# A change to a kernel

A Trainium2 kernel in Tile for eight cores. Each change is traced through the code before it is run; then its result is given, and at the end why.

## The inputs

From the reference program:

~~~python
kernel_name = 'mk_adj_ffn_d1_adj_r2_8df035'
_drawn_inputs = setup_float32
def setup_float32(seed: int=0):
    np.random.seed(seed)
    _w = jnp.asarray
    def _rec_inputs():
        import jax
        import jax.numpy as jnp
        _gk = jax.random.key(0)
        x = 4.136e-05 + 0.9999 * jax.random.normal(jax.random.fold_in(_gk, 1), (4096, 256), jnp.float32)
        _a = jax.random.bernoulli(jax.random.fold_in(_gk, 2), 0.000488281, (4096, 4096))
        _a = jnp.logical_or(_a, jnp.swapaxes(_a, -1, -2))
        _a = jnp.logical_or(_a, jnp.eye(4096, dtype=bool))
        _af = _a.astype(jnp.float32)
        adj = _af
        return (x, adj)
    x, adj = _rec_inputs()
    def _L0_gnn_setup():
        import jax, jax.numpy as jnp
        import numpy as np
        N = 8192
        D_IN = 256
        D_OUT = 256
        AVG_DEG = 32.0
        key = jax.random.key(0)
        k1, k2, k3, k4 = jax.random.split(key, 4)
        p = AVG_DEG / N
        adjacency = (jax.random.uniform(k1, (N, N)) < p).astype(jnp.float32)
        adjacency = jnp.maximum(adjacency, adjacency.T)
        node_degree = jnp.sum(adjacency, axis=1, keepdims=True) + 1.0
        x = jax.random.normal(k2, (N, D_IN), dtype=jnp.float32)
        W = jax.random.normal(k3, (D_IN, D_OUT), dtype=jnp.float32) * (1.0 / np.sqrt(D_IN))
        b = jax.random.normal(k4, (D_OUT,), dtype=jnp.float32) * 0.01
        return {'x': x, 'adjacency': adjacency, 'node_degree': node_degree, 'W': W, 'b': b}
    _L0_gnn_all = _L0_gnn_setup()
    _L0_gnn_in = {k: v for k, v in _L0_gnn_all.items() if k in ('W', 'b')}
    del _L0_gnn_all
    def _L0_ffn_setup():
        import jax, jax.numpy as jnp
        import numpy as np
        IN_DIM = 256
        HID = 512
        E = 16
        TOPK = 2
        key = jax.random.key(0)
        ks = jax.random.split(key, 8)
        s = 0.02
        x = jax.random.normal(ks[0], (4, 1024, IN_DIM), dtype=jnp.float32)
        Wr = jax.random.normal(ks[1], (IN_DIM, E), dtype=jnp.float32) * s
        br = jnp.zeros((E,), dtype=jnp.float32)
        W1 = jax.random.normal(ks[2], (E, IN_DIM, HID), dtype=jnp.float32) * s
        b1 = jnp.zeros((E, HID), dtype=jnp.float32)
        W2 = jax.random.normal(ks[3], (E, HID, IN_DIM), dtype=jnp.float32) * s
        b2 = jnp.zeros((E, IN_DIM), dtype=jnp.float32)
        return {'x': x, 'Wr': Wr, 'br': br, 'W1': W1, 'b1': b1, 'W2': W2, 'b2': b2}
    _L0_ffn_all = _L0_ffn_setup()
    _L0_ffn_in = {k: v for k, v in _L0_ffn_all.items() if k in ('Wr', 'br', 'W1', 'b1', 'W2', 'b2')}
    del _L0_ffn_all
    return {'x': x, 'adj': adj, 'L0_gnn_W': _L0_gnn_in['W'], 'L0_gnn_b': _L0_gnn_in['b'], 'L0_ffn_Wr': _L0_ffn_in['Wr'], 'L0_ffn_br': _L0_ffn_in['br'], 'L0_ffn_W1': _L0_ffn_in['W1'], 'L0_ffn_b1': _L0_ffn_in['b1'], 'L0_ffn_W2': _L0_ffn_in['W2'], 'L0_ffn_b2': _L0_ffn_in['b2']}
def setup_float32(seed=0):
    import zlib
    import numpy as np
    out = dict(_drawn_inputs(seed))
    spreads = {'L0_ffn_br': (0.0, 0.287), 'L0_ffn_b1': (0.0, 0.8), 'L0_ffn_b2': (0.0, 0.272)}
    factors = {'L0_gnn_b': 8.0}
    for name, (base, spread) in spreads.items():
        noise = np.random.default_rng([zlib.crc32(name.encode()), seed]).standard_normal(out[name].shape)
        drawn = base * np.exp(spread * noise) if base else spread * noise
        out[name] = jnp.asarray(drawn.astype(out[name].dtype))
    for name, factor in factors.items():
        out[name] = (out[name] * factor).astype(out[name].dtype)
    return out
def setup_inputs():
    return {k: jnp.asarray(v).astype(jnp.bfloat16) for k, v in setup_float32(0).items()}
~~~

## The kernel

This version passes the check below. Lines that stand in the diff are not repeated here, as marked.

~~~python
import concourse.bass as bass
import concourse.tile as tile
from concourse import mybir
from concourse.masks import make_identity
from concourse.libnrt import PhysicalAddress, get_dma_mask_from_physical, logical_to_physical_core_id
ALU = mybir.AluOpType
ACTF = mybir.ActivationFunctionType
BF = mybir.dt.bfloat16
FP16 = mybir.dt.float16
F32 = mybir.dt.float32
I32 = mybir.dt.int32
U32 = mybir.dt.uint32
U16 = mybir.dt.uint16
AX = mybir.AxisListType
PSUM = bass.MemoryType.PSUM
RG = [list(range(8))]
def input_shard_spec():
    s = ("core_a", "core_b", "hbm")
    return {"adj": (s, None)}
def kernel(tc, ins, outs):
    nc = tc.nc
    x, adj = ins["x"], ins["adj"]
    W, b = ins["L0_gnn_W"], ins["L0_gnn_b"]
    Wr, br = ins["L0_ffn_Wr"], ins["L0_ffn_br"]
    W1, b1, W2, b2 = ins["L0_ffn_W1"], ins["L0_ffn_b1"], ins["L0_ffn_W2"], ins["L0_ffn_b2"]
    out = outs[0]
    V, S, G, T = nc.vector, nc.scalar, nc.gpsimd, nc.tensor
# ... lines 28 to 33 stand in the diff
        W1sb = [sb.tile([128, 2, 512], BF, name=f"W1_{e}") for e in range(16)]
        W2sb = [sb.tile([128, 4, 256], BF, name=f"W2_{e}") for e in range(16)]
        Wsb = sb.tile([128, 2, 256], BF, name="Wsb")
        Wrsb = sb.tile([128, 2, 16], BF, name="Wrsb")
        bbc = sb.tile([128, 256], BF, name="bbc")
        brbc = sb.tile([128, 16], BF, name="brbc")
        b1sb = sb.tile([16, 512], BF, name="b1sb")
        b2sb = sb.tile([16, 256], BF, name="b2sb")
        nc.scalar.dma_start(out=Wsb[:], in_=W[:, :].rearrange("(r p) d -> p r d", p=128))
        nc.scalar.dma_start(out=Wrsb[:], in_=Wr[:, :].rearrange("(r p) e -> p r e", p=128))
        nc.scalar.dma_start(out=bbc[:], in_=b[:].partition_broadcast(128))
        nc.scalar.dma_start(out=brbc[:], in_=br[:].partition_broadcast(128))
        nc.scalar.dma_start(out=b1sb[:], in_=b1[:, :])
        nc.scalar.dma_start(out=b2sb[:], in_=b2[:, :])
        ident = sb.tile([128, 128], BF, name="ident")
        make_identity(nc, ident[:])
        ones = sb.tile([128, 128], BF, name="ones")
        V.memset(ones[:], 1.0)
        zeros = sb.tile([128, 512], BF, name="zeros")
        V.memset(zeros[:], 0.0)
        epst = sb.tile([128, 1], F32, name="epst")
        V.memset(epst[:], 1e-5)
        sq0 = sb.tile([128, 1], F32, name="sq0")
        S.activation(sq0[:], epst[:], ACTF.Sqrt)
        tri = sb.tile([128, 128], BF, name="tri")
        G.affine_select(out=tri[:], in_=ones[:], compare_op=ALU.is_gt, fill=0.0, base=0,
                        pattern=[[1, 128]], channel_multiplier=-1)
        def iota(shape, dt, pattern, base=0, cm=0, nm=""):
            t = sb.tile(shape, dt, name=nm)
            G.iota(t[:], pattern=pattern, base=base, channel_multiplier=cm, allow_small_or_imprecise_dtypes=True)
# ... lines 64 to 92 stand in the diff
            sd = wk.tile([128, n], F32, name="sd" + nm)
            rs = wk.tile([128, n], F32, name="rs" + nm, bufs=4)
            nmr = wk.tile([128, n], F32, name="nmr" + nm, bufs=4)
            S.activation(sd[:], mv[:, :, 1], ACTF.Sqrt, bias=epst[:], scale=1.0)
            V.reciprocal(rs[:], sd[:])
            V.scalar_tensor_tensor(nmr[:], mv[:, :, 0], -1.0, rs[:], op0=ALU.mult, op1=ALU.mult)
            return rs, nmr
# ... lines 100 to 105 stand in the diff
                nc.sync.dma_start(out=xr[:, c * 4:(c + 1) * 4, :],
                                  in_=x[c * 512:(c + 1) * 512, :].rearrange("(t p) d -> p t d", p=128))
            def ldA(it, c):
                nc.sync.dma_start_transpose(out=AT[it][:, c * 16:(c + 1) * 16, :],
                                            in_=adj[it * 128:(it + 1) * 128, c * 2048:(c + 1) * 2048])
            for c in range(4):
                ldx(c)
            ldA(0, 0)
            ldA(1, 0)
            ldx(4)
            ldx(5)
            ldA(2, 0)
            ldx(6)
            ldx(7)
# ... lines 120 to 125 stand in the diff
            degp = pp.tile([128, 4], F32, name="x")
            T.matmul(degp[:], zeros[:, 0:128], zeros[:, 0:4], start=True, stop=False, skip_group_check=True)
            wu = pp.tile([128, 512], F32, name="tp")
            for c in range(4):
                for k in range(4 if c < 3 else 12):
                    T.matmul(wu[:], zeros[:, 0:128], xr[:, c * 4:c * 4 + 2, :].rearrange("p t d -> p (t d)"), start=True, stop=True)
            def ln1(src, dst, n, stats, engs):
                mv = wk.tile([128, n, 2], F32, name="mv", bufs=4)
                for k in range(n):
                    if stats[k] == "S":
                        jk = wk.tile([128, 256], BF, name="jk")
                        e2 = wk.tile([128, 2], F32, name="e2")
                        S.activation(jk[:], src[:, k, :], ACTF.Square, scale=0.0625, accum_out=e2[:, 0:1])
                        S.activation(jk[:], src[:, k, :], ACTF.Identity, scale=1.0 / 256, accum_out=mv[:, k, 0:1])
                        V.tensor_tensor(e2[:, 1:2], mv[:, k, 0:1], mv[:, k, 0:1], op=ALU.mult)
                        V.tensor_tensor(mv[:, k, 1:2], e2[:, 0:1], e2[:, 1:2], op=ALU.subtract)
                        continue
                    st = wk.tile([128, 6], F32, name="st", bufs=4)
                    V.bn_stats(st[:], src[:, k, :])
                    V.bn_aggr(mv[:, k, :], st[:])
                rs, nmr = ln_coef(mv, n, "a")
                for k in range(n):
                    if engs[k] == "S":
                        S.activation(dst[:, k, :], src[:, k, :], ACTF.Identity, bias=nmr[:, k:k + 1], scale=rs[:, k:k + 1])
                    elif engs[k] == "G":
                        G.tensor_scalar(dst[:, k, :], src[:, k, :], rs[:, k:k + 1], nmr[:, k:k + 1], op0=ALU.mult, op1=ALU.add)
                    else:
                        V.tensor_scalar(dst[:, k, :], src[:, k, :], rs[:, k:k + 1], nmr[:, k:k + 1], op0=ALU.mult, op1=ALU.add)
            ln1(xo, xno, 4, "VVVV", "VVSS")
            for c in range(8):
                ln1(xr[:, c * 4:(c + 1) * 4, :], xn[:, c * 4:(c + 1) * 4, :], 4, "SVVV", "SGGV")
            def pre(it):
                xoT = pp.tile([128, 2, 128], BF, name="sm", bufs=2)
                for d in range(2):
                    T.transpose(xoT[:, d, :], xno[:, it, d * 128:(d + 1) * 128], ident[:])
                xoTs = wk.tile([128, 2, 128], BF, name="xoTs")
                S.copy(xoTs[:], xoT[:])
                zw = pp.tile([128, 256], F32, name="zp", bufs=2)
                for d in range(2):
                    T.matmul(zw[:], xoTs[:, d, :], Wsb[:, d, :], start=d == 0, stop=d == 1)
                V.tensor_tensor(zb[:, it, :], zw[:], bbc[:], op=ALU.add)
            plt = [pp.tile([128, 2, 2, 128], F32, name="pl", bufs=2) for _ in range(2)]
            for i in range(2):
                T.matmul(plt[i][:].rearrange("p a b c -> p (a b c)"), zeros[:, 0:128], zeros[:], start=True, stop=False,
                         skip_group_check=True)
            def agg(it, c):
                pl = plt[it // 2][:, it % 2, :, :]
                nz = fr.tile([128, 16, 128], BF, name="nz", bufs=2)
                V.tensor_scalar(nz[:], AT[it][:, c * 16:(c + 1) * 16, :], 0.0, None, op0=ALU.not_equal)
                for k in range(16):
                    jt = c * 16 + k
                    for d in range(2):
                        T.matmul(pl[:, d, :], xn[:, jt, d * 128:(d + 1) * 128], AT[it][:, jt, :], start=False,
                                 stop=c == 1 and k == 15, skip_group_check=True)
                    T.matmul(degp[:, it:it + 1], nz[:, k, :], ones[:, 0:1], start=False, stop=c == 1 and k == 15,
                             skip_group_check=True)
                if c == 0:
                    for d in range(2):
                        T.matmul(pl[:, d, :], xno[:, it, d * 128:(d + 1) * 128], ident[:], start=False, stop=False,
                                 skip_group_check=True)
                return pl
            def after(inst, prev):
                tc.add_manual_dep(inst.ins, prev.ins.name,
                                  mybir.DependencyInfo(mybir.DependencyClass.NoSync, mybir.DependencyReason.DATA),
                                  reason="order")
            marks = {}
            def keep_warm(n, prev):
                for _ in range(n):
                    after(T.matmul(acc[0][:, 0, :], zeros[:, 0:128], zeros[:, 0:256], start=True, stop=True,
                                   skip_group_check=True), prev)
            def post(it, pl):
                plT = wk.tile([128, 2, 128], BF, name="plT")
                S.copy(plT[:], pl[:])
                zp = pp.tile([128, 256], F32, name="zp", bufs=2)
                for d in range(2):
                    zi = T.matmul(zp[:], plT[:, d, :], Wsb[:, d, :], start=d == 0, stop=d == 1)
                if it == 3:
                    keep_warm(12, zi)
                    keep_warm(8, marks["rk2"])
                dg = wk.tile([128, 1], F32, name="dg")
                V.tensor_scalar(dg[:], degp[:, it:it + 1], 1.0, None, op0=ALU.max)
                V.reciprocal(dinv[:, it:it + 1], dg[:])
                z = wk.tile([128, 256], F32, name="z")
                V.scalar_tensor_tensor(z[:], zp[:], dinv[:, it:it + 1], zb[:, it, :], op0=ALU.mult, op1=ALU.add)
                x1 = wk.tile([128, 256], F32, name="x1")
                marks[f"x{it}"] = V.scalar_tensor_tensor(x1[:], z[:], 0.0, xo[:, it, :], op0=ALU.max, op1=ALU.add)
                st = wk.tile([128, 6], F32, name="st", bufs=4)
                V.bn_stats(st[:], x1[:])
                mv = wk.tile([128, 1, 2], F32, name="mvb")
                V.bn_aggr(mv[:, 0, :], st[:])
                h2 = h2a[:, it, :]
                sd = wk.tile([128, 1], F32, name="sdb")
                S.activation(sd[:], mv[:, :, 1], ACTF.Sqrt, bias=epst[:], scale=1.0)
                if it == 3:
                    rs = wk.tile([128, 1], F32, name="rsb")
                    V.reciprocal(rs[:], sd[:])
                    marks["h3"] = V.tensor_scalar(h2, x1[:], mv[:, 0, 0:1], rs[:], op0=ALU.subtract, op1=ALU.mult)
                else:
                    rs = wk.tile([128, 1], F32, name="rsb")
                    nm = wk.tile([128, 1], F32, name="nmrb")
# ... lines 226 to 232 stand in the diff
                    T.transpose(tp[:, r, :], h2[:, r * 128:(r + 1) * 128], ident[:])
                h2T = wk.tile([128, 2, 128], BF, name="h2T")
                S.copy(h2T[:], tp[:])
                lp = pp.tile([128, 16], F32, name="sm", bufs=2)
                for r in range(2):
                    li = T.matmul(lp[:], h2T[:, r, :], Wrsb[:, r, :], start=r == 0, stop=r == 1)
                if it == 3:
                    keep_warm(9, li)
                V.tensor_tensor(lg[:, it, :], lp[:], brbc[:], op=ALU.add)
                V.max(mx[:, it, :], lg[:, it, :])
                mi = wk.tile([128, 8], U32, name="mi", bufs=4)
                V.max_index(mi[:], mx[:, it, :], lg[:, it, :])
                V.tensor_tensor(oh[:, it, :, :], ie16[:].unsqueeze(1).to_broadcast([128, 2, 16]),
                                mi[:, 0:2].unsqueeze(2).to_broadcast([128, 2, 16]), op=ALU.is_equal)
                rk = pp.tile([128, 16], F32, name="tp")
                for c in range(2):
                    T.matmul(rk[:], tri[:], oh[:, it, c, :], start=c == 0, stop=it == 0 and c == 1)
                for j in range(it):
                    for c in range(2):
                        marks[f"rk{it}"] = T.matmul(rk[:], ones[:], oh[:, j, c, :], start=False,
# ... lines 253 to 272 stand in the diff
            S.copy(b1T[:], bt[:])
            for it in range(4):
                pre(it)
            for it in range(4):
                agg(it, 0)
            acc = []
            for it in range(4):
                if it == 3:
                    pl3 = agg(it, 1)
                    acc.append(pp.tile([128, 2, 256], F32, name="pl", bufs=2))
                    post(it, pl3)
                else:
                    post(it, agg(it, 1))
# ... lines 286 to 334 stand in the diff
                             start=it == 0, stop=it == 3)
                if r == 1:
# ... lines 337 to 350 stand in the diff
                hp = pp.tile([128, 4, 2, 64], F32, name="zp", bufs=2)
                x_ = xg[i, "s"]
                for t in range(k):
                    for m in range(4):
                        for r in range(2):
                            T.matmul(hp[:, m, t, :], tiles[2 * i + t][0][:, r, m * 128:(m + 1) * 128],
# ... lines 357 to 369 stand in the diff
                k = ntl(i)
                yp = pp.tile([128, 2, 2, 64], F32, name="sm", bufs=2)
                for t in range(k):
                    for r in range(2):
# ... lines 374 to 380 stand in the diff
                ypt[i] = yT
            def tr(i):
# ... lines 383 to 396 stand in the diff
                    T.matmul(acc[it // 2][:, it % 2, :], Ct[i][:, it * 128:(it + 1) * 128], ot[i][:], start=False,
                             stop=i == NP - 1 and it % 2 == 1, skip_group_check=True)
            def ldst(ks):
                for k in ks:
                    ekr = nc.values_load(eki[0:1, k:k + 1], engines=SP, min_val=0, max_val=15)
                    nc.sync.dma_start(out=Wk[k][0][:], in_=W1[bass.ds(ekr, 1), :, :].rearrange("a (r p) h -> p (a r) h", p=128))
                    nc.sync.dma_start(out=Wk[k][1][:], in_=W2[bass.ds(ekr, 1), :, :].rearrange("a (r p) h -> p (a r) h", p=128))
            with tc.manual_schedule(engines={mybir.EngineType.PE, mybir.EngineType.Activation}):
# ... lines 405 to 416 stand in the diff
                V.tensor_tensor(sel[:], ex[:], Ma[:], op=ALU.mult)
                sm = sb.tile([128, 4], F32, name="sm_")
# ... lines 419 to 478 stand in the diff
                                     skip_group_check=True)
# ... lines 480 to 487 stand in the diff
                        w2m(i)
                    if i == 1:
                        ct = pp.tile([16, 4, 128], BF, name="tp")
                        for it in range(4):
                            T.transpose(ct[:, it, :], cb[:, it, :], ident[:])
                        S.copy(cbT[:], ct[:])
                    if i == 3:
                        E = sb.tile([16, 16], BF, name="E")
                        V.tensor_scalar(E[:], ek[0:16, :], ipart[0:16, :], None, op0=ALU.is_equal)
                        bk = pp.tile([128, 4, 16], F32, name="tp")
# ... lines 498 to 519 stand in the diff
                V.tensor_tensor(res[it // 2][:, it % 2, :], acc[it // 2][:, it % 2, :], xb[:, it, :], op=ALU.add)
            for h in range(2):
                nc.scalar.dma_start(out=out[h * 256:(h + 1) * 256, :].rearrange("(q p) d -> p q d", p=128), in_=res[h][:])
            with tc.collective(replica_groups=RG, shared_outs=[e_[:] for e_ in every], sems=2) as cc:
                for arm in tc.SwitchCoreId([mybir.EngineType.Pool], n=256):
                    rank = arm.logical % 8
                    first = arm.logical - rank
                    def phys(r):
                        return logical_to_physical_core_id(first + r, arm.node_id_4)
                    if not rank:
                        cc.wait_entry_barrier(synchronizes=[e_[:] for e_ in every])
                    for h in range(2):
                        if rank:
                            dst = PhysicalAddress.from_phys(phys(0), node_id=arm.node_id_4)
                            cc.remote_dma(every[h][:, rank - 1, :], res[h][:].rearrange("p q d -> p (q d)"),
                                          remote_sem=cc.sems[h], pid=dst.pnc, routing_id=dst.rid,
                                          dma_engine_mask=get_dma_mask_from_physical(int(arm) % 128, phys(0)))
                        else:
                            n = sum(bin(get_dma_mask_from_physical(phys(r), int(arm) % 128)).count("1") for r in range(1, 8))
                            cc.wait_inc(cc.sems[h], n, acquire=[every[h][:]])
            for h in range(2):
                with nc.allow_non_contiguous_dma(reason="rows of 512 bytes"):
                    for q in range(2):
                        (nc.sync if h else nc.scalar).dma_start(
                            out=out[512:4096, :].rearrange("(r h q p) d -> h q p r d", r=7, h=2, q=2, p=128)[h, q],
                            in_=every[h][:, :, q * 256:(q + 1) * 256])
~~~

## The check

Each version is built for the chip and then run in the instruction-level simulator with its race detector on. The run must end, and the outputs must be finite and agree with the reference within bounds. A version can fail by a data race, a semaphore race, a deadlock, NaN or inf, wrong values, a read of memory that it has not written, or a refusal by the build. The simulator fills memory that was never written with NaN and refuses most reads of bytes that still belong to an earlier tile. Tile gives a tile its slot at its first write; tiles of one tag take their slots in the order in which the code first writes them, while other ready work may be reordered; a deadlock over slots is found when the kernel is built.

## Change 1, to the kernel above

~~~diff
--- before.py
+++ after.py
@@ -28,6 +28,8 @@
     pid = nc.partition_id()
     SP = [mybir.EngineType.SP]
     NOV = 15
+    NP = 16
+    NB = 0
     with tc.sbuf_pool(name="sb", bufs=1) as sb, tc.tile_pool(name="wk", bufs=2) as wk:
         xo = sb.tile([128, 4, 256], BF, name="xo")
         nc.scalar.dma_start(out=xo[:], in_=x[bass.ds(pid * 512, 512), :].rearrange("(t p) d -> p t d", p=128))
@@ -64,29 +66,27 @@
             return t
         ie16 = iota([128, 16], U32, [[1, 16]], nm="ie16")
         it64 = iota([128, 64], FP16, [[1, 64]], base=1, nm="it64")
-        itov = iota([128, NOV * 64], FP16, [[1, NOV * 64]], base=1, nm="itov")
         it512 = iota([128, 512], FP16, [[1, 512]], nm="it512")
         ipart = iota([128, 1], F32, [[0, 1]], cm=1, nm="ipart")
+        z16 = sb.tile([128, 16], F32, name="z16")
+        V.memset(z16[:], 0.0)
         thr = iota([128, 7], F32, [[64, 7]], base=64, nm="thr")
         kk = iota([128, 16], F32, [[1, 16]], nm="kk")
-        vals = sb.tile([128, 4, 5], BF, name="vals")
-        G.iota(vals[:, :, 0:1], pattern=[[0, 4], [0, 1]], base=0, channel_multiplier=1, allow_small_or_imprecise_dtypes=True)
-        G.iota(vals[:, :, 1:2], pattern=[[128, 4], [0, 1]], base=0, channel_multiplier=0, allow_small_or_imprecise_dtypes=True)
-        ess = sb.tile([128, 8], F32, name="ess")
-        G.iota(ess[0:64, :], pattern=[[2, 8]], base=0, channel_multiplier=0, allow_small_or_imprecise_dtypes=True)
-        G.iota(ess[64:128, :], pattern=[[2, 8]], base=1, channel_multiplier=0, allow_small_or_imprecise_dtypes=True)
+        i128 = iota([128, 128], FP16, [[1, 128]], nm="i128")
+        tokc = iota([128, 4], F32, [[128, 4]], cm=1, nm="tokc")
+        e64 = iota([128, 16], F32, [[64, 16]], base=-1, nm="e64")
+        k2 = iota([128, 16], F32, [[-64, 16]], base=960, nm="k2")
         h2d = nc.dram_tensor("h2d", [512, 256], BF)
-        xno = sb.tile([128, 4, 256], BF, name="xno")
+        every = [sb.tile([128, 7, 512], BF, name=f"every{h}") for h in range(2)]
         h2a = sb.tile([128, 4, 256], BF, name="h2a")
         xb = sb.tile([128, 4, 256], F32, name="xb")
-        zb = sb.tile([128, 4, 256], F32, name="zb")
         dinv = sb.tile([128, 4], F32, name="dinv")
         Ma = sb.tile([128, 4, 16], BF, name="Ma")
         oh = sb.tile([128, 4, 2, 16], BF, name="oh")
         lg = sb.tile([128, 4, 16], F32, name="lg")
         mx = sb.tile([128, 4, 8], F32, name="mx")
         R1 = sb.tile([128, 4, 16], FP16, name="R1")
-        Pst = sb.tile([128, 4, 1024], BF, name="Pst")
+        Pst = sb.tile([128, 4, 512], BF, name="Pst")
         b1T = sb.tile([128, 4, 16], F32, name="b1T")
         cbT = sb.tile([16, 4, 128], BF, name="cbT")
         def ln_coef(mv, n, nm):
@@ -100,6 +100,8 @@
         with tc.tile_pool(name="pp", bufs=1, space=PSUM) as pp:
           with tc.tile_pool(name="fr", bufs=1) as fr:
             xr = fr.tile([128, 32, 256], BF, name="xr")
+            zb = fr.tile([128, 4, 256], F32, name="zb")
+            xno = fr.tile([128, 4, 256], BF, name="xno")
             xn = fr.tile([128, 32, 256], BF, name="xn")
             AT = [fr.tile([128, 32, 128], BF, name=f"AT{i}") for i in range(4)]
             def ldx(c):
@@ -120,6 +122,8 @@
             ldA(3, 0)
             for it in range(4):
                 ldA(it, 1)
+            for h in range(2):
+                G.memset(every[h][:], 0.0)
             for e in range(16):
                 nc.sync.dma_start(out=W1sb[e][:], in_=W1[e, :, :].rearrange("(r p) h -> p r h", p=128))
                 nc.sync.dma_start(out=W2sb[e][:], in_=W2[e, :, :].rearrange("(r p) h -> p r h", p=128))
@@ -226,7 +230,7 @@
                     V.reciprocal(rs[:], sd[:])
                     V.scalar_tensor_tensor(nm[:], mv[:, :, 0], -1.0, rs[:], op0=ALU.mult, op1=ALU.mult)
                     S.activation(h2, x1[:], ACTF.Identity, bias=nm[:], scale=rs[:])
-                nc.sync.dma_start(out=h2d[it * 128:(it + 1) * 128, :], in_=h2)
+                G.dma_start(out=h2d[it * 128:(it + 1) * 128, :], in_=h2)
                 G.tensor_tensor(xb[:, it, :], x1[:], h2, op=ALU.add)
                 tp = pp.tile([128, 2, 128], BF, name="sm", bufs=2)
                 for r in range(2):
@@ -253,20 +257,18 @@
                                                     stop=j == it - 1 and c == 1)
                 V.tensor_tensor(Ma[:, it, :], oh[:, it, 0, :], oh[:, it, 1, :], op=ALU.add)
                 V.scalar_tensor_tensor(R1[:, it, :], rk[:], 1.0, Ma[:, it, :], op0=ALU.add, op1=ALU.mult)
-                G.tensor_copy(vals[:, it, 2:3], mi[:, 0:1])
             def mkP(it):
                 if it < 2:
-                    df = fr.tile([128, 1024], BF, name="df", bufs=1)
-                    G.tensor_tensor(df[:].rearrange("p (e s) -> p e s", e=16),
-                                    it64[:].unsqueeze(1).to_broadcast([128, 16, 64]),
-                                    R1[:, it, :].unsqueeze(2).to_broadcast([128, 16, 64]), op=ALU.subtract)
+                    df = fr.tile([128, 512], BF, name="df", bufs=1)
+                    G.tensor_tensor(df[:].rearrange("p (e s) -> p e s", e=8),
+                                    it64[:].unsqueeze(1).to_broadcast([128, 8, 64]),
+                                    R1[:, it, 0:8].unsqueeze(2).to_broadcast([128, 8, 64]), op=ALU.subtract)
                     after(V.tensor_scalar(Pst[:, it, :], df[:], 0.0, None, op0=ALU.is_equal), marks["x3" if it == 0 else "h3"])
                     return
-                ne = 4
-                for e in range(0, 16, ne):
-                    V.tensor_tensor(Pst[:, it, e * 64:(e + ne) * 64].rearrange("p (e s) -> p e s", e=ne),
-                                    it64[:].unsqueeze(1).to_broadcast([128, ne, 64]),
-                                    R1[:, it, e:e + ne].unsqueeze(2).to_broadcast([128, ne, 64]), op=ALU.is_equal)
+                for e in range(0, 8, 4):
+                    V.tensor_tensor(Pst[:, it, e * 64:(e + 4) * 64].rearrange("p (e s) -> p e s", e=4),
+                                    it64[:].unsqueeze(1).to_broadcast([128, 4, 64]),
+                                    R1[:, it, e:e + 4].unsqueeze(2).to_broadcast([128, 4, 64]), op=ALU.is_equal)
             bt = pp.tile([128, 4, 16], BF, name="tp")
             for m in range(4):
                 T.transpose(bt[:, m, :], b1sb[:, m * 128:(m + 1) * 128], ident[0:16, 0:16])
@@ -286,49 +288,21 @@
             for it in range(4):
                 mkP(it)
           with tc.tile_pool(name="stg", bufs=1, reuse_waits="tile") as sg:
-            Pov = sg.tile([128, 4, NOV * 64], BF, name="Pov")
-            Wk = [(sg.tile([128, 2, 512], BF, name=f"w1k{k}"), sg.tile([128, 4, 256], BF, name=f"w2k{k}")) for k in range(11)] \
-                + [(W1sb[k], W2sb[k]) for k in range(NOV - 11)]
+            Wk = [(sg.tile([128, 2, 512], BF, name=f"w1k{k}"), sg.tile([128, 4, 256], BF, name=f"w2k{k}")) for k in range(13)] \
+                + [(W1sb[k], W2sb[k]) for k in range(NOV - 13)]
             tiles = [(W1sb[e], W2sb[e]) for e in range(16)] + Wk
-            every = [sg.tile([128, 7, 512], BF, name=f"every{h}") for h in range(2)]
-            for h in range(2):
-                G.memset(every[h][:], 0.0)
             acc.append(pp.tile([128, 2, 256], F32, name="pl", bufs=2))
             for i in range(2):
                 T.matmul(acc[i][:].rearrange("p a b -> p (a b)"), zeros[:, 0:128], zeros[:], start=True, stop=False,
                          skip_group_check=True)
             b1k = sb.tile([128, 4, 16], F32, name="b1k")
-            def meta(P, ng, ntile, es, nm):
-                tw = pp.tile([128, 8, 5], F32, name="tp")
-                for g in range(ng):
-                    n = min(128, ntile * 64 - g * 128)
-                    for it in range(4):
-                        T.matmul(tw[0:n, g, :], P[:, it, g * 128:g * 128 + n], vals[:, it, :], start=it == 0, stop=it == 3)
-                tws = sb.tile([128, 8, 5], F32, name="tws" + nm)
-                if ntile % 2:
-                    V.tensor_copy(tws[:, 0:ng - 1, :], tw[:, 0:ng - 1, :])
-                    V.tensor_copy(tws[0:64, ng - 1, :], tw[0:64, ng - 1, :])
-                    V.memset(tws[64:128, ng - 1, :], 0.0)
-                else:
-                    V.tensor_copy(tws[:], tw[:])
-                toki = sb.tile([128, 8], U32, name="toki" + nm)
-                V.tensor_tensor(toki[:], tws[:, :, 0], tws[:, :, 1], op=ALU.add)
-                tok = sb.tile([128, 8], F32, name="tok" + nm)
-                V.tensor_tensor(tok[:], tws[:, :, 0], tws[:, :, 1], op=ALU.add)
-                w = sb.tile([128, 8], F32, name="w" + nm)
-                V.tensor_tensor(w[:], tws[:, :, 2], es[:], op=ALU.is_equal)
-                V.tensor_tensor(w[:], w[:], tws[:, :, 3], op=ALU.mult)
-                V.tensor_tensor(w[:], w[:], tws[:, :, 4], op=ALU.add)
-                return tok, w, toki
             xg, xd, hst, ypt, ot, Ct = {}, {}, {}, {}, {}, {}
-            NP = 16
             ntl = lambda i: 1 if i == NP - 1 else 2
-            meta_r = {}
             def gather(G_, r):
                 if r == 0:
                     xg[G_] = pp.tile([128, 2, 256], F32, name="x")
                     for h in range(2):
-                        xg[2 * G_ + h, "s"] = wk.tile([128, 2, 128], BF, name="xg", bufs=4)
+                        xg[2 * G_ + h, "s"] = sg.tile([128, 2, 128], BF, name="xg", bufs=4)
                 xgp = xg[G_]
                 for it in range(4):
                     T.matmul(xgp[:, r, :], h2a[:, it, r * 128:(r + 1) * 128], Pst[:, it, G_ * 256:G_ * 256 + 256],
@@ -337,14 +311,14 @@
                     for h in range(2):
                         S.copy(xg[2 * G_ + h, "s"][:], xgp[:, :, h * 128:(h + 1) * 128])
             def fetch(i):
-                xd[i] = sg.tile([128, 256], BF, name="xd", bufs=6)
+                xd[i] = sg.tile([128, 256], BF, name="xd", bufs=12)
                 G.indirect_dma_start(xd[i][:], None, h2d[:, :],
-                                     bass.IndirectOffsetOnAxis(ap=meta_r[i // 8][2][:, i % 8:i % 8 + 1], axis=0))
+                                     bass.IndirectOffsetOnAxis(ap=toki[:, i:i + 1], axis=0))
             def trx(i):
                 xp = pp.tile([128, 2, 128], BF, name="x")
                 for r in range(2):
                     T.transpose(xp[:, r, :], xd[i][:, r * 128:(r + 1) * 128], ident[:])
-                xg[i, "s"] = wk.tile([128, 2, 128], BF, name="xg", bufs=4)
+                xg[i, "s"] = sg.tile([128, 2, 128], BF, name="xg", bufs=4)
                 V.tensor_copy(xg[i, "s"][:], xp[:])
             def w1(i):
                 k = ntl(i)
@@ -357,13 +331,13 @@
                                      x_[:, r, t * 64:t * 64 + 64], start=r == 0, stop=r == 1)
                 bT = b1T if i < 8 else b1k
                 g = i % 8
-                hb = wk.tile([128, 4, 2, 64], F32, name="hb")
+                hb = sg.tile([128, 4, 2, 64], F32, name="hb", bufs=2)
                 V.tensor_tensor(hb[:, :, 0:k, :], hp[:, :, 0:k, :],
                                 bT[:, :, g * 2:g * 2 + k].unsqueeze(3).to_broadcast([128, 4, k, 64]), op=ALU.add)
                 hst[i] = hb
             def gel(i):
                 k = ntl(i)
-                hs = wk.tile([128, 4, 2, 64], BF, name="hs")
+                hs = sg.tile([128, 4, 2, 64], BF, name="hs", bufs=2)
                 S.activation(hs[:, :, 0:k, :], hst[i][:, :, 0:k, :], ACTF.Gelu)
                 hst[i] = hs
             def w2m(i):
@@ -374,7 +348,7 @@
                         for m in range(4):
                             T.matmul(yp[:, r, t, :], tiles[2 * i + t][1][:, m, r * 128:(r + 1) * 128],
                                      hst[i][:, m, t, :], start=m == 0, stop=m == 3)
-                yT = wk.tile([128, 2, 128], BF, name="yT")
+                yT = sg.tile([128, 2, 128], BF, name="yT", bufs=2)
                 if k == 1:
                     V.memset(yT[:, :, 64:128], 0.0)
                 S.copy(yT[:, :, 0:k * 64].rearrange("p r (t s) -> p r t s", s=64), yp[:, :, 0:k, :])
@@ -383,14 +357,19 @@
                 tp = pp.tile([128, 2, 128], BF, name="tp")
                 for r in range(2):
                     T.transpose(tp[:, r, :], ypt[i][:, r, :], ident[:])
-                o = wk.tile([128, 256], BF, name="o", bufs=4)
+                if i < NB:
+                    if i % 2 == 0:
+                        ot[i] = ot[i + 1] = sg.tile([128, 2, 256], BF, name="o2", bufs=2)
+                    S.copy(ot[i][:, i % 2, :].rearrange("p (r d) -> p r d", r=2), tp[:])
+                    if i % 2 == 1:
+                        nc.scalar.dma_start(out=od[(i - 1) * 128:(i + 1) * 128, :].rearrange("(h p) d -> p h d", p=128), in_=ot[i][:])
+                    return
+                o = sg.tile([128, 256], BF, name="o", bufs=4)
                 S.copy(o[:].rearrange("p (r d) -> p r d", r=2), tp[:])
                 ot[i] = o
             def mkC(i):
-                tok, w, _ = meta_r[i // 8]
-                g = i % 8
-                C = wk.tile([128, 512], BF, name="C", bufs=3)
-                V.tensor_scalar(C[:], it512[:], tok[:, g:g + 1], w[:, g:g + 1], op0=ALU.is_equal, op1=ALU.mult)
+                C = sg.tile([128, 512], BF, name="C", bufs=3)
+                V.tensor_scalar(C[:], it512[:], tw[:, 0, i:i + 1], tw[:, 1, i:i + 1], op0=ALU.is_equal, op1=ALU.mult)
                 Ct[i] = C
             def comb(i):
                 for it in range(4):
@@ -405,12 +384,71 @@
                 cp = pp.tile([128, 16], F32, name="tp")
                 for j in range(4):
                     T.matmul(cp[:], ones[:], Ma[:, j, :], start=j == 0, stop=j == 3)
+                cmp = wk.tile([128, 16, 7], F32, name="cmp")
+                V.tensor_tensor(cmp[:], cp[:].unsqueeze(2).to_broadcast([128, 16, 7]),
+                                thr[:].unsqueeze(1).to_broadcast([128, 16, 7]), op=ALU.is_gt)
+                nov = sb.tile([128, 16], F32, name="nov")
+                V.reduce_sum(nov[:], cmp[:], axis=AX.X)
+                inc_ = sb.tile([128, 16], F32, name="inc_")
+                V.tensor_tensor_scan(inc_[:], nov[:], z16[:], 0.0, op0=ALU.add, op1=ALU.add)
+                obm = sb.tile([128, 16], F32, name="obm")
+                V.tensor_tensor(obm[:], inc_[:], nov[:], op=ALU.subtract)
+                V.scalar_tensor_tensor(obm[:], obm[:], 64.0, k2[:], op0=ALU.mult, op1=ALU.add)
+                t1 = sb.tile([128, 4, 16], F32, name="t1")
+                V.tensor_tensor(t1[:], R1[:], e64[:].unsqueeze(1).to_broadcast([128, 4, 16]), op=ALU.add)
+                av = sb.tile([128, 4, 16], F32, name="av")
+                V.scalar_tensor_tensor(av[:], R1[:], 64.0, obm[:].unsqueeze(1).to_broadcast([128, 4, 16]), op0=ALU.is_gt, op1=ALU.mult)
+                V.tensor_tensor(av[:], av[:], t1[:], op=ALU.add)
+                a1 = sb.tile([128, 4, 2, 16], F32, name="a1")
+                V.tensor_tensor(a1[:], av[:].unsqueeze(2).to_broadcast([128, 4, 2, 16]), oh[:], op=ALU.mult)
+                sl = sb.tile([128, 8], F32, name="sl")
+                V.reduce_sum(sl[:], a1[:].rearrange("p a b e -> p (a b) e"), axis=AX.X)
+                si = sb.tile([128, 8], U32, name="si")
+                V.tensor_copy(si[:], sl[:])
+                sa = sb.tile([128, 8], U32, name="sa")
+                V.tensor_scalar(sa[:], si[:], 7, None, op0=ALU.logical_shift_right)
+                sbi = sb.tile([128, 8], U32, name="sbi")
+                V.tensor_scalar(sbi[:], si[:], 127, None, op0=ALU.bitwise_and)
+                sbf = sb.tile([128, 8], F32, name="sbf")
+                V.tensor_copy(sbf[:], sbi[:])
+                Bh = sg.tile([128, 8, 128], FP16, name="Bh")
+                Ah = sb.tile([128, 8, 16], FP16, name="Ah")
+                AV = sb.tile([128, 2, 8, 16], FP16, name="AV")
+                V.tensor_tensor(Ah[:], ie16[:].unsqueeze(1).to_broadcast([128, 8, 16]),
+                                sa[:].unsqueeze(2).to_broadcast([128, 8, 16]), op=ALU.is_equal)
+                V.tensor_tensor(AV[:, 0, :, :].rearrange("p (t c) e -> p t (c e)", c=2),
+                                Ah[:].rearrange("p (t c) e -> p t (c e)", c=2),
+                                tokc[:].unsqueeze(2).to_broadcast([128, 4, 32]), op=ALU.mult)
+                for k in range(8):
+                    V.tensor_scalar(Bh[:, k, :], i128[:], sbf[:, k:k + 1], None, op0=ALU.is_equal)
                 nlg = sb.tile([128, 4, 16], F32, name="nlg")
                 V.tensor_tensor(nlg[:], lg[:], mx[:, :, 0:1].to_broadcast([128, 4, 16]), op=ALU.subtract)
                 ex = sb.tile([128, 4, 16], F32, name="ex")
                 S.activation(ex[:], nlg[:], ACTF.Exp)
                 gl = sb.tile([128, 1], F32, name="gl")
                 S.activation(gl[:], ex[:, 0, 0:1], ACTF.Gelu)
+                gather(0, 0)
+                gather(0, 1)
+                w1(0)
+                gel(0)
+                tw = sb.tile([128, 2, 16], F32, name="tw")
+                toki = sb.tile([128, 16], U32, name="toki")
+                def meta(v):
+                    mp = pp.tile([128, 16], F32, name="tp")
+                    for k in range(8):
+                        T.matmul(mp[:], Bh[:, k, :], AV[:, v, k, :], start=k == 0, stop=k == 7)
+                    if v == 0:
+                        V.tensor_copy(toki[:], mp[:])
+                    V.tensor_copy(tw[:, v, :], mp[:])
+                ekc = sg.tile([128, 16, 16], F32, name="ekc", bufs=2)
+                V.tensor_tensor(ekc[:], inc_[:].unsqueeze(1).to_broadcast([128, 16, 16]),
+                                kk[:].unsqueeze(2).to_broadcast([128, 16, 16]), op=ALU.is_le)
+                ek = sb.tile([128, 16], F32, name="ek")
+                V.reduce_sum(ek[:], ekc[:], axis=AX.X)
+                V.tensor_scalar(ek[:], ek[:], 15.0, None, op0=ALU.min)
+                eki = sb.tile([128, 16], I32, name="eki")
+                V.tensor_copy(eki[:], ek[:])
+                ldst(range(13))
                 Z = sb.tile([128, 4], F32, name="Z")
                 V.reduce_sum(Z[:], ex[:], axis=AX.X)
                 sel = sb.tile([128, 4, 16], F32, name="sel")
@@ -419,60 +457,24 @@
                 V.reduce_sum(sm[:], sel[:], axis=AX.X)
                 den = sb.tile([128, 4], F32, name="den")
                 V.scalar_tensor_tensor(den[:], Z[:], 1e-9, sm[:], op0=ALU.mult, op1=ALU.max)
-                rd = sb.tile([128, 4], F32, name="rd")
-                V.reciprocal(rd[:], den[:])
+                wt = sb.tile([128, 4, 2], F32, name="wt")
+                V.reciprocal(wt[:, :, 0], den[:])
+                V.scalar_tensor_tensor(wt[:, :, 1], sm[:], -1.0, wt[:, :, 0], op0=ALU.add, op1=ALU.mult)
                 cb = sb.tile([128, 4, 16], BF, name="cb")
-                V.tensor_tensor(cb[:], sel[:], rd[:].unsqueeze(2).to_broadcast([128, 4, 16]), op=ALU.mult)
-                w2 = sb.tile([128, 4], F32, name="w2")
-                V.scalar_tensor_tensor(w2[:], sm[:], -1.0, rd[:], op0=ALU.add, op1=ALU.mult)
-                V.tensor_copy(vals[:, :, 4], w2[:])
-                V.tensor_tensor(vals[:, :, 3], rd[:], w2[:], op=ALU.subtract)
-                gather(0, 0)
-                gather(0, 1)
-                w1(0)
-                gel(0)
-                cmp = wk.tile([128, 16, 7], F32, name="cmp")
-                V.tensor_tensor(cmp[:], cp[:].unsqueeze(2).to_broadcast([128, 16, 7]),
-                                thr[:].unsqueeze(1).to_broadcast([128, 16, 7]), op=ALU.is_gt)
-                nov = sb.tile([128, 16], F32, name="nov")
-                V.reduce_sum(nov[:], cmp[:], axis=AX.X)
-                inc_ = sb.tile([128, 16], F32, name="inc_")
-                z16 = sb.tile([128, 16], F32, name="z16")
-                V.memset(z16[:], 0.0)
-                V.tensor_tensor_scan(inc_[:], nov[:], z16[:], 0.0, op0=ALU.add, op1=ALU.add)
-                ekc = wk.tile([128, 16, 16], F32, name="ekc")
-                V.tensor_tensor(ekc[:], inc_[:].unsqueeze(1).to_broadcast([128, 16, 16]),
-                                kk[:].unsqueeze(2).to_broadcast([128, 16, 16]), op=ALU.is_le)
-                ek = sb.tile([128, 16], F32, name="ek")
-                V.reduce_sum(ek[:], ekc[:], axis=AX.X)
-                V.tensor_scalar(ek[:], ek[:], 15.0, None, op0=ALU.min)
-                eki = sb.tile([128, 16], I32, name="eki")
-                V.tensor_copy(eki[:], ek[:])
-                obm = sb.tile([128, 16], F32, name="obm")
-                V.tensor_tensor(obm[:], inc_[:], nov[:], op=ALU.subtract)
-                V.tensor_scalar(obm[:], obm[:], 64.0, -64.0, op0=ALU.mult, op1=ALU.add)
-                av = sb.tile([128, 4, 16], F32, name="av")
-                V.tensor_tensor(av[:], R1[:], obm[:].unsqueeze(1).to_broadcast([128, 4, 16]), op=ALU.add)
-                V.scalar_tensor_tensor(av[:], R1[:], 64.0, av[:], op0=ALU.is_gt, op1=ALU.mult)
-                a1 = sb.tile([128, 4, 16], F32, name="a1")
-                V.tensor_tensor(a1[:], av[:], oh[:, :, 0, :], op=ALU.mult)
-                q = sb.tile([128, 2, 4], F32, name="q")
-                V.reduce_sum(q[:, 0, :], a1[:], axis=AX.X)
-                qa = sb.tile([128, 4], F32, name="qa")
-                V.reduce_sum(qa[:], av[:], axis=AX.X)
-                V.tensor_tensor(q[:, 1, :], qa[:], q[:, 0, :], op=ALU.subtract)
-                ldst(range(11))
+                V.tensor_tensor(cb[:], sel[:], wt[:, :, 0:1].to_broadcast([128, 4, 16]), op=ALU.mult)
+                V.tensor_tensor(AV[:, 1, :, :], Ah[:], wt[:].rearrange("p t c -> p (t c)").unsqueeze(2).to_broadcast([128, 8, 16]),
+                                op=ALU.mult)
                 for i in range(NP + 1):
                     if i + 1 < NP:
                         w1(i + 1)
                     if 0 < i:
                         tr(i - 1)
                     if i == 0:
-                        meta_r[0] = meta(Pst, 8, 16, ess, "s")
+                        meta(0)
+                        for k in range(4, NP):
+                            fetch(k)
                     if i + 1 < NP:
                         gel(i + 1)
-                    if i == 2:
-                        ldst(range(11, NOV))
                     if i == 3:
                         for it in range(4):
                             T.matmul(acc[it // 2][:, it % 2, :], cbT[:, it, :], b2sb[:], start=False, stop=False,
@@ -480,8 +482,9 @@
                     if i == 0:
                         gather(1, 0)
                         gather(1, 1)
-                        for k in range(4, 8):
-                            fetch(k)
+                    if i == 1:
+                        meta(1)
+                        ldst(range(13, NOV))
                     if 2 <= i < NP - 2:
                         trx(i + 2)
                     if i < NP:
@@ -498,22 +501,9 @@
                         for m in range(4):
                             T.matmul(bk[:, m, :], b1sb[:, m * 128:(m + 1) * 128], E[:], start=True, stop=True)
                         V.tensor_copy(b1k[:], bk[:])
-                        eso = sb.tile([128, 8], F32, name="eso")
-                        e2 = ek[:].rearrange("p (g t) -> p g t", t=2)
-                        V.tensor_copy(eso[0:64, :], e2[0:64, :, 0])
-                        V.tensor_copy(eso[64:128, :], e2[64:128, :, 1])
-                    if i == 4:
-                        meta_r[1] = meta(Pov, 8, NOV, eso, "o")
-                    if 4 <= i < 12:
-                        fetch(i + 4)
-                    if i < NP:
+                    if NB <= i < NP:
                         mkC(i)
-                    if i < 4:
-                        P2 = sg.tile([128, NOV * 64], BF, name="P2", bufs=2)
-                        V.tensor_scalar(Pov[:, i, :], itov[:], q[:, 0, i:i + 1], None, op0=ALU.is_equal)
-                        V.tensor_scalar(P2[:], itov[:], q[:, 1, i:i + 1], None, op0=ALU.is_equal)
-                        (G if i < 2 else V).tensor_tensor(Pov[:, i, :], Pov[:, i, :], P2[:], op=ALU.add)
-                    if 0 < i:
+                    if NB < i:
                         comb(i - 1)
             res = [sb.tile([128, 2, 256], BF, name=f"res{i}") for i in range(2)]
             for it in range(4):
~~~

### Trace

1. The hunks, in order.
 - NP=16 moves to the top and NB=0 is added there.
 - Constants: `itov`, `vals`, `ess` leave; `z16`, `i128`, `tokc`, `e64`, `k2` arrive. `every` moves to `sb`, `zb`/`xno` go to `fr`, `Pst` halves to 512 columns.
 - `every` is memset early on GpSimd.
 - The `h2d` store moves from sync to GpSimd.
 - `mkP` makes 8 experts only.
 - `Pov` and the old `meta` are removed. `Wk` has 13 own tiles plus 2 borrowed. `xg`, `hb`, `hs`, `yT`, `o`, `C`, `ekc` move from `wk` to `sg`; `xd` has 12 bufs.
 - `tr` gains an NB branch; `mkC` reads `tw[:, 0, i:i+1]` and `tw[:, 1, i:i+1]`.
 - New slot arithmetic, `Bh`, `Ah`, `AV`, `meta(v)`, `tw`, `toki`, `wt`.
 - Loop: `meta(0)` and 12 fetches at i=0, `meta(1)` and `ldst(range(13, NOV))` at i=1, `mkC`/`comb` under NB.

2. Space, after the change. `fr`: 16384 (xr) + 4096 (zb) + 2048 (xno) + 16384 (xn) + 32768 (AT) + 8192 (nz) + 1024 (df) = 80896 bytes. `sg`: 53248 (Wk) + 2048 (xg) + 6144 (xd) + 4096 (hb) + 2048 (hs) + 1024 (yT) + 2048 (o) + 3072 (C) + 2048 (Bh) + 2048 (ekc) = 77824, and it follows `fr`. `sb` comes to roughly 107 KB and `wk` to about 10 KB after losing about 16 KB. Together that is near 199 KB, against the about 208 KiB (212992 bytes) usable per partition that the Trainium skill's SBUF page gives. The margin is over 10 KB.

3. `Pst` with 512 columns: is anything beyond column 511 read? `gather` reads `G_ * 256:G_ * 256 + 256` and is called for G_ = 0 and 1 only, so the last column is 511. The old `meta(Pst, 8, 16, ...)`, which needed 1024, is gone. `df` is `[128, 512]` with e=8, matching `R1[:, it, 0:8]`.

4. Slot numbers. R1 is rank+1 for a selected expert. For R1=1, e=3, `t1` = 1 + 192 − 1 = 192, the first slot of tile 3. For R1=65, e=3 and no earlier overflow, `obm` = 0·64 + (960 − 192) = 768 and `t1` = 65 + 191 = 256, so the slot is 1024, the first overflow slot. With 1024 assignments, at most 15 overflow tiles arise, so the largest slot is below 1984, and `sa` stays within 0..15. Unselected experts are removed by `oh`. FP16 holds token numbers up to 511 exactly.

5. `meta(v)`: `Bh[:, k, :]` is [128, 128] and `AV[:, v, k, :]` is [128, 16], giving `mp` [128, 16] with slot-in-group on partitions and group along the row. That matches `toki[:, i:i + 1]` and `tw[:, v, i:i+1]`. All eight matmuls share one group with start at k=0. `wt[:, :, 0]` is 1/den and `wt[:, :, 1]` is (sm−1)/den, the same two weights as before, since the top exponential is 1.

6. Fetches. At i=0 `meta(0)` writes `toki`, then fetches 4..15 follow: 12 tiles in 12 `xd` slots, with no slot reuse. `trx(i + 2)` runs for i=2..13, reading xd[4]..xd[15]. `xg` has 4 slots: xg[4] is first written at i=2, after `w1(0)` has consumed slot 0, and `w1(4)` comes at i=3. The order is consistent.

7. Borrowed weights. `Wk[13]`, `Wk[14]` are `W1sb[0]`/`W2sb[0]` and `W1sb[1]`/`W2sb[1]`. Their old readers are `w1(0)`, before the loop, and `w2m(0)` at i=0. `ldst(range(13, NOV))` is at i=1, later in program order, and the new readers are groups 14 and 15. Tile sees both as ordinary accesses.

8. PSUM tag "tp", one slot. `cp` is drained by the `cmp` instruction, now placed directly after it, then `mp` of `meta(0)`. At i=1 come `tr(0)`, `meta(1)`, `ct`. On ACT, the copy out of `tr(0)` precedes `gel(2)`, so the PE's wait for `mp` of `meta(1)` can be met. No cycle is visible.

9. Who writes `tw` before each `mkC`? The allocation is `tw = sb.tile([128, 2, 16], F32, name="tw")` with no memset. The only writer is `V.tensor_copy(tw[:, v, :], mp[:])` inside `meta(v)`. Trip i=0 calls `meta(0)`, which fills `tw[:, 0, :]` alone. Later in the same trip, `if NB <= i < NP: mkC(i)` with NB=0 runs `mkC(0)`, which reads `tw[:, 0, 0:1]` and `tw[:, 1, 0:1]`.

10. Is `tw[:, 1, 0:1]` written by then? `meta(1)` stands under `if i == 1:`, one trip later. Tile takes dependencies from traced order, so the copy in `meta(1)` becomes a write after `mkC(0)`'s read, not a producer for it. No reordering can put it first. The read finds 4 bytes per partition of a permanent `sb` tile that nothing has written. For i=1, `meta(1)` precedes `mkC(1)`, and i=15 is likewise fed. Only trip 0 is affected.

11. Consequence. `C` for group 0 multiplies its one-hot by that scalar with `op1=ALU.mult`. With NaN-filled memory, every element of C becomes NaN, a zero one-hot included, and `comb(0)` at i=1 would add it into all of `acc`. In the old code both the token and the weight came from a single `meta` at i=0, so the hazard is new.

12. Remaining places. The early `every` memsets precede core 0's entry barrier, which names `every`. The store to `h2d` from GpSimd has equal dtypes, so no cast. The branch naming `od` is dead with NB=0, and no printed use of `vals`, `itov` or `q` survives.

13. Weighing: the slot arithmetic, space and slot reuse hold. The certain fault is the read of `tw[:, 1, 0:1]` in `mkC(0)` before `meta(1)`, on every core and schedule. NaN in the output would only be its consequence. The forecast is a failure by a read of memory never written.

Verdict before the run: it reads memory that it has not written, or goes out of bounds (chance of passing: 4 in 100).

### Result

The version read memory that it had not written, or went out of bounds.

~~~text
concourse.bass_interp.WorkerFailure: Worker process crashed during simulation: 1 (exit code 1), 2 (exit code 1), 3 (exit code 1), 4 (exit code 1), 5 (exit code 1), 6 (exit code 1), 7 (exit code 1), 8 (exit code 1)
Worker 1 raised RuntimeError: Attempt to read data for sbuf tensor tw_1321 (id: 269) accessed memory that's uninitialized
(The other workers' errors are in this exception's `raised`, and on stderr.)
~~~

## Trying a fix

Steps 9 to 11 found this fault: `tw_1321` is the tile `tw`, and worker 1 is the first of the eight that report it. The weight row of `tw` needs its producer before `mkC(0)`, so `meta(1)` has to run in trip 0, while `ldst(range(13, NOV))` stays in trip 1.

~~~diff
--- before.py
+++ after.py
@@ -483,6 +483,6 @@
                         gather(1, 0)
                         gather(1, 1)
+                        meta(1)
                     if i == 1:
-                        meta(1)
                         ldst(range(13, NOV))
                     if 2 <= i < NP - 2:
~~~

`meta(1)` now follows `gather(1, 1)` in trip 0, ahead of `mkC(0)`, and its inputs `Bh` and `AV[:, 1, :, :]` are written before the loop. No space is added. On the single "tp" slot, its `mp` waits only for the copies out of `meta(0)`, and `tr(0)` then waits for one copy, so no cycle appears. The remaining risk is a fault in the later trips or the output, which the stop in trip 0 could have hidden. Chance of passing: 88 in 100.

The patched version passed the check.

The run confirms that with `meta(1)` in trip 0 the version passes; it was not run on a chip. The patch cures the fault, and no trip-0 read of `tw` is left without a writer. It gives up the later place of `meta(1)`, so its eight matmuls now stand ahead of `w2m(0)`. "has to run in trip 0" is too strict: `mkC(0)` could instead be deferred to trip 1, after `meta(1)` and before `comb(0)` (not run). "the first of the eight that report it" goes too far: eight workers crashed, but only worker 1's error is printed.

## Why change 1 failed

No Vector instruction may read a byte of an SBUF tile before it is written: the refusal comes from the message, the order from the code. Before the change one `meta` call at i=0 returned both the token and the weight. A chip would be harmed: by the code, group 0 would be combined with leftover bytes as its weight (not run).

The trace in hindsight. The forecast of the failure was right, by the real cause; steps 9 and 10 decided it, and they hold. Recounted: 80896 and 77824 bytes, slots 192 and 1024, the bound 1984, and the fetches 4 to 15 all hold. Step 2 used rough totals for `sb` and `wk`. The patched version keeps the slot arithmetic, the fetches and the space, and adds `meta(1)` to the "tp" tiles of trip 0, ahead of `tr(0)`, so those doubts close in the simulator. The NaN of step 11 is not reached, since the read is refused first.

To carry over. When one computation is split into two calls that fill halves of one tile in different loop trips, check the first trip of every consumer: each half it reads needs a writer earlier in program order, under the loop guards and constants as set.
